# A change to a kernel

A Trainium2 kernel in raw Bass. Each change is traced through the code before it is run; then its result is given, and at the end why.

## The inputs

The reference program's inputs, by name, type and shape:

~~~text
L0_attn_x: float32 [4, 1024, 128]
L0_attn_Wq: float32 [16, 128, 64]
L0_attn_Wk: float32 [16, 128, 64]
L0_attn_Wv: float32 [16, 128, 64]
L0_attn_proj_w: float32 [128, 1024]
L0_attn_proj_b: float32 [128]
L0_ffn_gate_w: float32 [16, 128]
L0_ffn_gate_bias: float32 [16]
L0_ffn_Wg: float32 [16, 64, 128]
L0_ffn_Wu: float32 [16, 64, 128]
L0_ffn_Wd: float32 [16, 128, 64]
L0_ffn_Ws_g: float32 [128, 128]
L0_ffn_Ws_u: float32 [128, 128]
L0_ffn_Ws_d: float32 [128, 128]
L1_attn_norm_w: float32 [128]
L1_attn_skip_w: float32 [256, 128]
L1_attn_in_w: float32 [256, 128]
L1_attn_conv_w: float32 [256, 4]
L1_attn_conv_b: float32 [256]
L1_attn_wd1: float32 [64, 256]
L1_attn_wd2: float32 [256, 64]
L1_attn_wd2_b: float32 [256]
L1_attn_wb: float32 [16, 256]
L1_attn_wc: float32 [16, 256]
L1_attn_A_log: float32 [256, 16]
L1_attn_W_D: float32 [256]
L1_attn_out_w: float32 [128, 256]
L1_ffn_wr: float32 [128, 8]
L1_ffn_br: float32 [8]
L1_ffn_w1: float32 [8, 128, 512]
L1_ffn_b1: float32 [8, 512]
L1_ffn_w2: float32 [8, 512, 128]
L1_ffn_b2: float32 [8, 128]
~~~

## The kernel

This version passes the check below. Parts that the changes do not touch are left out, as marked.

~~~python
from contextlib import ExitStack
import numpy as np
import concourse.bass as bass
from concourse import mybir
ALU = mybir.AluOpType
ACT = mybir.ActivationFunctionType
AX = mybir.AxisListType
F32 = mybir.dt.float32
BF16 = mybir.dt.bfloat16
I32 = mybir.dt.int32
P = 128
B, S, E = 4, 1024, 128
NTOK = B * S
TILES = NTOK // P
EPS = 1e-5
HEADS, HD = 16, 64
GROUP_TOK = 64
POS = GROUP_TOK * HEADS
PT = POS // P
TT = GROUP_TOK // PT
PAIRS = HEADS // 2
PARTS = 3
MROWS = PARTS * PT
KAUG = HD + MROWS
class Chain:
    def __init__(self, eng, sem, base=0):
        self.eng, self.sem, self.base, self.n = eng, sem, base, 0
# ... lines 28 to 31 left out
def bc(ap, n):
    return ap.unsqueeze(len(ap.shape)).broadcast_to([*ap.shape, n])
def start_at_one(sp, *sems):
    for s in sems:
        sp.sem_inc(s, 1)
LN_CHUNKS = 4
CT = TILES // LN_CHUNKS
def layernorm_block(nc, tag, x, xT, half, ident, keep_norm, loads, xh=None, xl=None, splits=(), x_dram=None, rms_w=None, rows=None):
# ... lines 40 to 47 stand in the diff
        steps, var_ready, rstd_ready, norm_ready = sem("steps"), sem("var_ready"), sem("rstd_ready"), sem("norm_ready")
        turned, evicted, weights_loaded = sem("turned"), sem("evicted"), sem("weights_loaded")
        if xh is not None:
            high_ready, low_ready = sem("high_ready"), sem("low_ready")
        if x_dram is not None:
            x_loaded = [sem(f"x_loaded{c}") for c in range(LN_CHUNKS)]
# ... lines 54 to 59 stand in the diff
                for c in range(LN_CHUNKS):
                    sl = slice(c * CT, (c + 1) * CT)
                    sp.dma_start(x[:, sl], x_dram.rearrange("(t p) e -> p t e", p=P)[:, sl]).then_inc(x_loaded[c], 16)
            for dst, src in loads:
                sp.dma_start(dst, src).then_inc(weights_loaded, 16)
            sp.wait_ge(weights_loaded, 16 * len(loads))
# ... lines 66 to 97 stand in the diff
                dve.tensor_tensor(low, w, high, ALU.subtract).then_inc(low_ready, 1)
            for q in range(TILES // 4 if xl is not None else 0):
                dve.wait_ge(evicted, 2 * q + 2)
                sl = slice(q * 512, (q + 1) * 512)
# ... lines 102 to 112 stand in the diff
                pe.wait_ge(norm_ready, c + 1)
                for k in range(CT):
                    n = c * CT + k
                    if k % 4 == 0 and n >= 16:
                        pe.wait_ge(evicted, len(outs) * (n // 4 - 3))
                    pe.transpose(ps[:, (n // 4) % 4, (k % 4) * P:(k % 4 + 1) * P], xn[:, c % ring, k, :], ident[:]).then_inc(turned, 1)
        @block.scalar
        def _(act):
            if rms_w is not None:
                act.wait_ge(weights_loaded, 16 * len(loads))
            for q in range(TILES // 4):
                act.wait_ge(turned, 4 * q + 4)
                scale = 1.0 if rms_w is None else rms_w[:, 0:1]
                func = ACT.Copy if rms_w is None else ACT.Identity
                for dst in outs:
                    act.activation(dst[:, q * 512:(q + 1) * 512], ps[:, q % 4, :], func, scale=scale).then_inc(evicted, 1)
            act.wait_ge(weights_loaded, 16 * len(loads))
            for w, high, low in splits:
                act.activation(high, w, ACT.Copy).then_inc(high_ready, 1)
def attention_block(nc, xh, xl, wq, wk, wv, identb, mask_qk, mask_kq, row_mask, vd, od):
    with ExitStack() as ctx:
        sb = lambda n, s, d=F32: ctx.enter_context(nc.sbuf_tensor(f"at_{n}", s, d))
        sem = lambda n: ctx.enter_context(nc.semaphore(f"at_{n}"))
# ... lines 136 to 174 left out
        block = ctx.enter_context(nc.Block())
        SCORE_ORDER = [7, 6, 5, 4, 3, 2, 1, 0]
        MAX_ORDER = [7, 6, 5, 4, 0, 3, 2, 1]
        def pieces(order):
            cut = [(t, lo, min(t + 1, lo + 4)) for t in order for lo in range(0, t + 1, 4)]
# ... lines 180 to 185 left out
        def project(pe, what, tile, rows=None):
# ... lines 187 to 403 left out
        def upper_part(act, which, tile, before=None):
# ... lines 405 to 492 left out
def projection_block(nc, x, wp, bias, od, ident):
    with ExitStack() as ctx:
        sb = lambda n, s, d=F32: ctx.enter_context(nc.sbuf_tensor(f"pr_{n}", s, d))
        sem = lambda n: ctx.enter_context(nc.semaphore(f"pr_{n}"))
        KC = HEADS * HD // P
        o = sb("o", [P, 2, KC, P])
        oT = sb("oT", [P, 2, KC, P])
        psT = ctx.enter_context(nc.psum_tensor("pr_psT", [P, 2, KC * P], F32))
        psY = ctx.enter_context(nc.psum_tensor("pr_psY", [P, 2, 512], F32))
        loaded = [sem("loaded0"), sem("loaded1")]
        turned, o_turned, y_ps, added, biased = sem("turned"), sem("o_turned"), sem("y_ps"), sem("added"), sem("biased")
        block = ctx.enter_context(nc.Block())
        ROUNDS = TILES // 2
        @block.sync
        def _(sp):
            start_at_one(sp, added, turned, y_ps)
            with sp.Fori(0, ROUNDS) as r:
                for s in range(2):
                    sp.wait_ge(turned, 2 * r + 1)
                    sp.dma_start(o[:, s], od[bass.ds((2 * r + s) * P, P), :].rearrange("p (k c) -> p k c", c=P)).then_inc(loaded[s], 16)
            for s in range(2):
                sp.wait_ge(loaded[s], 16 * ROUNDS)
# ... lines 515 to 529 left out
        def _(act):
            with act.Fori(0, ROUNDS) as r:
                for s in range(2):
                    act.wait_ge(turned, 2 * r + s + 2)
                    act.wait_ge(y_ps, 2 * r + 1)
                    act.activation(oT[:, s], psT[:, s, :], ACT.Copy).then_inc(o_turned, 1)
        @block.vector
        def _(dve):
            dve.tensor_tensor(x[:], x[:], bias.unsqueeze(1).broadcast_to([P, TILES, E]), ALU.add).then_inc(biased, 1)
            dve.wait_ge(biased, 1)
            with dve.Fori(0, ROUNDS) as r:
                for s in range(2):
                    dve.wait_ge(y_ps, 2 * r + s + 2)
                    xt = x[:, bass.ds(2 * r + s, 1), :]
                    dve.tensor_tensor(xt, xt, psY[:, s:s + 1, 0:E], ALU.add).then_inc(added, 1)
# ... lines 545 to 551 left out
        step(dve.tensor_tensor(cnt[..., 0:n - d], cnt[..., 0:n - d], ge, ALU.subtract))
def split_parts(step, dve, parts, v, rest):
    step(dve.tensor_copy(parts[0], v))
    step(dve.tensor_tensor(rest, v, parts[0], ALU.subtract))
    step(dve.tensor_copy(parts[1], rest))
    step(dve.tensor_tensor(parts[2], rest, parts[1], ALU.subtract))
# ... lines 558 to 564 stand in the diff
    with ExitStack() as ctx:
        sb = lambda n, s, d=F32: ctx.enter_context(nc.sbuf_tensor(f"m0_{n}", s, d))
        sem = lambda n: ctx.enter_context(nc.semaphore(f"m0_{n}"))
        cwT = sb("cwT", [PARTS * NE, NTOK], BF16)
        with ExitStack() as rc:
            rb = lambda n, s, d=F32: rc.enter_context(nc.sbuf_tensor(f"r0_{n}", s, d))
# ... lines 571 to 576 left out
            logits, scored, steps, turned, evicted, parts_ready = (rc.enter_context(nc.semaphore(f"r0_{n}")) for n in (
# ... lines 578 to 580 left out
            def _(pe):
                for k in range(TILES):
                    ins = pe.matmul(psL[:, k, :], xT[:, k * P:(k + 1) * P], wgate[:], start=k == 0, stop=k == TILES - 1, skip_group_check=True)
                ins.then_inc(logits, 1)
                pe.wait_ge(parts_ready, 1)
                for k in range(TILES):
                    if k % 8 == 0 and k >= 32:
                        pe.wait_ge(evicted, k // 8 - 3)
                    out = psW[0:PARTS * NE, k // 8, :].bitcast(BF16)[:, (k % 8) * P:(k % 8 + 1) * P]
                    pe.transpose(out, parts[:, k].rearrange("p a b -> p (a b)"), identb).then_inc(turned, 1)
            @block.scalar
            def _(act):
                act.wait_ge(logits, 1)
                act.activation(scores[:], psL[:], ACT.Sigmoid).then_inc(scored, 1)
                for q in range(TILES // 8):
                    act.wait_ge(turned, 8 * q + 8)
                    act.activation(cwT[:, q * 1024:(q + 1) * 1024], psW[0:PARTS * NE, q, :].bitcast(BF16), ACT.Copy).then_inc(evicted, 1)
            @block.vector
            def _(dve):
# ... lines 600 to 622 left out
                step(dve.reciprocal(den[:], den[:]))
                step(dve.tensor_scalar(den[:], den[:], SCALE, None, ALU.mult))
                step(dve.tensor_tensor(v[:], v[:], bc(den[:], NE), ALU.mult))
                split_parts(step, dve, [parts[:, :, k, :] for k in range(PARTS)], v[:], t[:])
                dve.sem_inc(parts_ready, 1)
# ... lines 628 to 696 stand in the diff
    PAD = KW - 1
    with ExitStack() as ctx:
        sb = lambda n, s, d=F32: ctx.enter_context(nc.sbuf_tensor(f"mb_{n}", s, d))
        u = sb("u", [P, CH, NTOK])
        gate = sb("gate", [P, CH, NTOK])
# ... lines 702 to 704 left out
        with ExitStack() as c1:
            sb1 = lambda n, s, d=F32: c1.enter_context(nc.sbuf_tensor(f"mc_{n}", s, d))
            sem = lambda n: c1.enter_context(nc.semaphore(f"mc_{n}"))
            xin = sb1("xin", [P, CH, PAD + S])
            conv = sb1("conv", [P, 2, S])
            ps = c1.enter_context(nc.psum_tensor("mc_ps", [P, 2, CH, TB], F32))
# ... lines 711 to 715 left out
            def _(sp):
                start_at_one(sp, conv_ready, gate_ready, in_ready, u_ready)
            @block.tensor
            def _(pe):
                with pe.Fori(0, B) as b:
                    for h in range(2):
                        tok = xT[:, bass.ds(b * S + h * TB, TB)]
# ... lines 723 to 726 left out
                    for h in range(2):
                        tok = xT[:, bass.ds(b * S + h * TB, TB)]
# ... lines 729 to 767 left out
        with ExitStack() as c2:
            sb2 = lambda n, s, d=F32: c2.enter_context(nc.sbuf_tensor(f"md_{n}", s, d))
            sem = lambda n: c2.enter_context(nc.semaphore(f"md_{n}"))
# ... lines 771 to 779 left out
            def _(sp):
                start_at_one(sp, bc_steps, pos_ready, z1_ready, z2_ps, abs_ready)
# ... lines 782 to 846 left out
        with ExitStack() as c3:
            sb3 = lambda n, s, d=F32: c3.enter_context(nc.sbuf_tensor(f"ms_{n}", s, d))
            sem = lambda n: c3.enter_context(nc.semaphore(f"ms_{n}"))
# ... lines 850 to 861 left out
            def _(sp):
                for z in four:
                    sp.sem_inc(z, 4)
                sp.sem_inc(bc_out, 2)
                start_at_one(sp, ends)
# ... lines 867 to 888 left out
            def _(act):
# ... lines 890 to 894 left out
                with act.Fori(0, B) as b:
                    take_bc(b, 0, 0)
                    take_bc(b, 0, 1)
                    for w in range(UNITS):
# ... lines 899 to 901 left out
                        act.activation(decay[:, w % 2, :], delta[:, c, bass.ds(b * S, S)], ACT.Exp,
                                       scale=aneg[:, c, n:n + 1]).then_inc(decay_ready, 1)
# ... lines 904 to 906 left out
            def _(pool):
                with pool.Fori(0, B) as b:
                    pool.wait_ge(du_ready, b + 1)
                    for w in range(UNITS):
                        n, c = w // CH, w % CH
                        if c == 0:
                            pool.wait_ge(bc_out, 2 * (NS * b + n) + 3)
                        pool.wait_ge(state_ready, UNITS * b + w + 3)
                        pool.tensor_tensor(inject[:, w % 2, :], du[:, c, :], b_all[:, n % 2, :], ALU.mult).then_inc(inject_ready, 1)
# ... lines 916 to 943 left out
        with ExitStack() as c4:
            sem = lambda n: c4.enter_context(nc.semaphore(f"mo_{n}"))
            yT = c4.enter_context(nc.sbuf_tensor("mo_yT", [P, 2, TB], F32))
            psY = c4.enter_context(nc.psum_tensor("mo_psY", [P, 2, TB], F32))
            psT = c4.enter_context(nc.psum_tensor("mo_psT", [P, 2, TB], F32))
            y_ps, y_out, y_turned, added = (sem(n) for n in ("y_ps", "y_out", "y_turned", "added"))
            block = c4.enter_context(nc.Block())
            @block.sync
            def _(sp):
                start_at_one(sp, added, y_out, y_turned)
# ... lines 954 to 968 left out
            def _(act):
                with act.Fori(0, BLOCKS // 2) as r:
                    for s in range(2):
                        act.wait_ge(y_ps, 2 * r + s + 1)
                        act.wait_ge(y_turned, 2 * r + 1)
                        act.activation(yT[:, s, :], psY[:, s, :], ACT.Copy).then_inc(y_out, 1)
            @block.vector
            def _(dve):
                with dve.Fori(0, BLOCKS // 2) as r:
                    for s in range(2):
                        dve.wait_ge(y_turned, 2 * r + s + 2)
                        xt = x[:, bass.ds(BT * (2 * r + s), BT), :]
                        dve.tensor_tensor(xt, xt, psT[:, s, :].rearrange("p (t e) -> p t e", e=E), ALU.add).then_inc(added, 1)
# ... lines 982 to 986 left out
def moe1_block(nc, x, xT, rows, wr, br, lower8, upper, ones, numbers, b2, ident, w_rows, xs_d, ys_d, passed, out):
    NE, HC = 8, 4
    with ExitStack() as ctx:
        sb = lambda n, s, d=F32: ctx.enter_context(nc.sbuf_tensor(f"m1_{n}", s, d))
        sem = lambda n: ctx.enter_context(nc.semaphore(f"m1_{n}"))
        slot = sb("slot", [P, TILES], I32)
        w_row = sb("w_row", [P, SORTED + LOOKAHEAD], I32)
        with ExitStack() as rc:
# ... lines 995 to 999 left out
            tiles, ends, starts = (rb(n, [P, NE]) for n in ("tiles", "ends", "starts"))
            place, expert = rb("place", [P, TILES]), rb("expert", [P, SORTED + LOOKAHEAD])
            passed_ends = rb("passed_ends", [P, SORTED + LOOKAHEAD, NE])
            blank = rb("blank", [P, 8, E])
            psL = rc.enter_context(nc.psum_tensor("r1_psL", [P, TILES, NE], F32))
            psR = rc.enter_context(nc.psum_tensor("r1_psR", [P, 2, TILES, NE], F32))
            psW = rc.enter_context(nc.psum_tensor("r1_psW", [P, 2, 512], F32))
            psB = rc.enter_context(nc.psum_tensor("r1_psB", [P, 2, 512], F32))
            (logits, steps, turned, evicted, hot_ready, hotb_ready, counted, b2_ps, b2_added, blank_ready, blanked, slot_ready,
             sorted_) = (rc.enter_context(nc.semaphore(f"r1_{n}")) for n in (
                "logits", "steps", "turned", "evicted", "hot_ready", "hotb_ready", "counted", "b2_ps", "b2_added", "blank_ready",
                "blanked", "slot_ready", "sorted"))
            block = rc.enter_context(nc.Block())
            @block.sync
            def _(sp):
                sp.wait_ge(blank_ready, 1)
                for k in range(SORTED // 8):
                    sp.dma_start(xs_d[k * 8 * P:(k + 1) * 8 * P].rearrange("(t p) e -> p t e", p=P), blank[:]).then_inc(blanked, 16)
                sp.wait_ge(blanked, 16 * (SORTED // 8))
            @block.tensor
            def _(pe):
                for k in range(TILES):
                    ins = pe.matmul(psL[:, k, :], xT[:, k * P:(k + 1) * P], wr[:], start=k == 0, stop=k == TILES - 1, skip_group_check=True)
                ins.then_inc(logits, 1)
                pe.wait_ge(hotb_ready, 1)
                for k, m in enumerate((upper, ones)):
                    ins = pe.matmul(psR[:, k].rearrange("p t e -> p (t e)"), m, hot[:].rearrange("p t e -> p (t e)"),
                                    start=k == 0, stop=k == 1, skip_group_check=True)
                ins.then_inc(counted, 1)
                pe.wait_ge(hot_ready, 1)
                for q in range(TILES // 4 + 1):
                    if q < TILES // 4:
                        if q >= 2:
                            pe.wait_ge(evicted, q - 1)
                        for k in range(4):
                            ins = pe.transpose(psW[0:NE, q % 2, k * P:(k + 1) * P], v[:, 4 * q + k, :], ident[:])
                        ins.then_inc(turned, 1)
                    if q >= 1:
                        pe.wait_ge(evicted, q)
                        if q >= 3:
                            pe.wait_ge(b2_added, q - 2)
# ... lines 1041 to 1043 left out
                        ins.then_inc(b2_ps, 1)
            @block.scalar
            def _(act):
                for q in range(TILES // 4):
                    act.wait_ge(turned, q + 1)
                    act.activation(hotT[:, q * 512:(q + 1) * 512], psW[0:NE, q % 2, :], ACT.Copy).then_inc(evicted, 1)
            @block.vector
            def _(dve):
                step = Chain(dve, steps)
                dve.memset(blank[:], 0.0).then_inc(blank_ready, 1)
                dve.wait_ge(logits, 1)
                step(dve.tensor_tensor(v[:], psL[:], br.unsqueeze(1).broadcast_to([P, TILES, NE]), ALU.add))
                rank_steps(step, dve, cnt[:], t[:], v[:], NE, lower8)
                step(dve.tensor_scalar(v[:], cnt[:], 0.5, None, ALU.is_lt))
                dve.sem_inc(hot_ready, 1)
                step(dve.tensor_copy(hot[:], v[:]))
                dve.sem_inc(hotb_ready, 1)
                dve.wait_ge(counted, 1)
                restart, limits, tile_no, part_no = (numbers[:, a:b] for a, b in NUMBERS)
                step(dve.tensor_copy(total[:], psR[:, 1].rearrange("p t e -> p e t")))
                step(dve.tensor_tensor_scan(before[:].rearrange("p e t -> p (e t)"), restart, total[:].rearrange("p e t -> p (e t)"), 0.0,
                                            ALU.mult, ALU.add))
                step(dve.tensor_tensor(t[:].rearrange("p t e -> p (t e)").rearrange("p (e t) -> p e t", e=NE), bc(before[:, :, TILES - 1], TILES),
                                       limits.unsqueeze(1).broadcast_to([P, NE, TILES]), ALU.is_gt))
                step(dve.tensor_reduce(tiles[:], t[:].rearrange("p t e -> p (t e)").rearrange("p (e t) -> p e t", e=NE), AX.X, ALU.add))
                step(dve.tensor_tensor(before[:], before[:], total[:], ALU.subtract))
                step(dve.tensor_tensor_scan(ends[:], restart[:, 1:1 + NE], tiles[:], 0.0, ALU.mult, ALU.add))
                step(dve.tensor_tensor(starts[:], ends[:], tiles[:], ALU.subtract))
                step(dve.tensor_scalar(starts[:], starts[:], float(P), None, ALU.mult))
                step(dve.tensor_tensor(before[:], before[:], bc(starts[:], TILES), ALU.add))
                step(dve.tensor_tensor(t[:], psR[:, 0], before[:].rearrange("p e t -> p t e"), ALU.add))
                step(dve.tensor_tensor(t[:], t[:], v[:], ALU.mult))
                step(dve.tensor_reduce(place[:], t[:], AX.X, ALU.add))
                step(dve.tensor_copy(slot[:], place[:]))
                dve.sem_inc(slot_ready, 1)
                step(dve.tensor_tensor(passed_ends[:], ends[:].unsqueeze(1).broadcast_to([P, SORTED + LOOKAHEAD, NE]), bc(tile_no, NE), ALU.is_le))
                step(dve.tensor_reduce(expert[:], passed_ends[:], AX.X, ALU.add))
                step(dve.tensor_scalar(expert[:], expert[:], NE - 1.0, float(P), ALU.min, ALU.mult))
                step(dve.tensor_scalar(w_row[:], expert[:], part_no, None, ALU.add))
                for q in range(TILES // 4):
                    dve.wait_ge(b2_ps, q + 1)
                    xt = x[:, 4 * q:4 * q + 4, :]
                    dve.tensor_tensor(xt, xt, psB[:, q % 2, :].rearrange("p (t e) -> p t e", e=E), ALU.add).then_inc(b2_added, 1)
            @block.gpsimd
            def _(pool):
                pool.wait_ge(slot_ready, 1)
                pool.wait_ge(blanked, 16 * (SORTED // 8))
                for k in range(TILES):
                    pool.indirect_dma_start(xs_d[:], bass.IndirectOffsetOnAxis(ap=slot[:, k:k + 1], axis=0), rows[:, k, :],
                                            None).then_inc(sorted_, 16)
                pool.wait_ge(sorted_, 16 * TILES)
        TR = 8
        ROUNDS = SORTED // TR
        w = sb("w", [P, 4, ROW1])
# ... lines 1098 to 1100 left out
        hid = sb("hid", [P, 2, HC, P])
        yo = sb("yo", [P, 2, 4, E])
        psX, psH, psY = (ctx.enter_context(nc.psum_tensor(f"m1_{n}", [P, 2, 512], F32)) for n in ("psX", "psH", "psY"))
        x_loaded, y_stored = ([sem(f"{n}{h}") for h in range(2)] for n in ("x_loaded", "y_stored"))
        w_loaded = [sem(f"w_loaded{k}") for k in range(4)]
        xsT_ready, h_ps, hid_ready, y_ps, y_out = two = [sem(n) for n in ("xsT_ready", "h_ps", "hid_ready", "y_ps", "y_out")]
        x_ps, row_ready = sem("x_ps"), sem("row_ready")
        experts = ctx.enter_context(ExitStack())
        block = experts.enter_context(nc.Block())
        @block.sync
        def _(sp):
            start_at_one(sp, *two, *y_stored)
            start_at_one(sp, *two)
            sp.sem_inc(y_ps, 2)
            sp.sem_inc(x_ps, TR)
            with sp.Fori(0, ROUNDS) as r:
                for h in range(2):
                    sp.wait_ge(x_ps, TR * r + 4 * h + 4)
                    sp.dma_start(xin[:, h], xs_d[bass.ds((TR * r + 4 * h) * P, 4 * P), :].rearrange("(t p) e -> p t e", p=P)).then_inc(x_loaded[h], 16)
            for h in range(2):
                sp.wait_ge(x_loaded[h], 16 * ROUNDS)
        @block.gpsimd
        def _(pool):
            with pool.Fori(0, ROUNDS) as r:
                for s in range(TR):
                    j = TR * r + s
                    pool.wait_ge(row_ready, 2 * r + s // 4 + 1)
                    pool.wait_ge(y_ps, j + 1)
                    pool.sem_inc(passed, 1)
                    pool.indirect_dma_start(w[:, s % 4, :], None, w_rows[:], bass.IndirectOffsetOnAxis(ap=row_now[:, s // 4, s % 4:s % 4 + 1], axis=0)
                                            ).then_inc(w_loaded[s % 4], 16)
# ... lines 1132 to 1176 left out
        def _(dve):
# ... lines 1178 to 1181 left out
            def take_y(r, s):
                dve.wait_ge(y_ps, TR * r + s + 5)
                if s % 4 == 0:
                    dve.wait_ge(y_stored[s // 4], 16 * r + 1)
                dve.tensor_copy(yo[:, s // 4, s % 4, :], psY[:, s % 2, 0:E]).then_inc(y_out, 1)
# ... lines 1187 to 1190 left out
            with dve.Fori(0, ROUNDS) as r:
                take_x(r, 0)
                for s in range(TR):
                    if s + 1 < TR:
                        take_x(r, s + 1)
                    if s:
                        take_y(r, s - 1)
                    if s == 5:
                        set_rows(0, bass.ds(TR * r + TR, 4))
                take_y(r, TR - 1)
                set_rows(1, bass.ds(TR * r + TR + 4, 4))
        experts.close()
        with ExitStack() as fc:
            fetched = [fc.enter_context(nc.semaphore(f"f1_fetched{q}")) for q in range(4)]
            added, stored = (fc.enter_context(nc.semaphore(f"f1_{n}")) for n in ("added", "stored"))
            block = fc.enter_context(nc.Block())
            @block.gpsimd
            def _(pool):
                for k in range(TILES):
                    pool.indirect_dma_start(rows[:, k, :], None, ys_d[:], bass.IndirectOffsetOnAxis(ap=slot[:, k:k + 1], axis=0)
                                            ).then_inc(fetched[k // 8], 16)
            @block.vector
            def _(dve):
                for q in range(4):
                    dve.wait_ge(fetched[q], 128)
                    xt = x[:, 8 * q:8 * q + 8, :]
                    dve.tensor_tensor(xt, xt, rows[:, 8 * q:8 * q + 8, :], ALU.add).then_inc(added, 1)
            @block.sync
            def _(sp):
                for q in range(4):
                    sp.wait_ge(added, q + 1)
                    sp.dma_start(out[8 * q * P:(8 * q + 8) * P].rearrange("(t p) e -> p t e", p=P), x[:, 8 * q:8 * q + 8, :]).then_inc(stored, 16)
                sp.wait_ge(stored, 64)
def four_layers(nc, a, out):
    with ExitStack() as ctx:
        sb = lambda n, s, d=F32: ctx.enter_context(nc.sbuf_tensor(n, s, d))
        x = sb("x", [P, TILES, E])
        xT = sb("xT", [P, NTOK])
        ident = sb("ident", [P, P])
        identb = sb("identb", [P, P], BF16)
        half = sb("half", [P, CT])
        vd = nc.dram_tensor("v_by_token", [NTOK + P, HEADS * 2 * HD], BF16).ap()
        od = nc.dram_tensor("heads_out", [NTOK, HEADS * HD], F32).ap()
        xs_d, ys_d = (nc.dram_tensor(n, [SORTED * P, E], F32).ap() for n in ("sorted_in", "sorted_out"))
        const_ready = ctx.enter_context(nc.semaphore("const_ready"))
        const_loaded = ctx.enter_context(nc.semaphore("const_loaded"))
        passed = ctx.enter_context(nc.semaphore("passed"))
        with nc.Block() as block:
            @block.sync
            def _(sp):
                sp.dma_start(ident[:], a["ident"]).then_inc(const_loaded, 16)
                sp.dma_start(identb[:], a["identb"]).then_inc(const_loaded, 16)
                sp.wait_ge(const_loaded, 32)
            @block.vector
            def _(dve):
                dve.memset(half[:], -0.5).then_inc(const_ready, 1)
                dve.wait_ge(const_ready, 1)
# ... lines 1248 to 1250 left out
        def cut(c, w, names):
            parts = {n: [c.enter_context(nc.sbuf_tensor(f"w_{n}{k}", list(a[n].shape), BF16))[:] for k in "hl"] for n in names}
            return parts, [(w[n], *parts[n]) for n in names]
        with ExitStack() as c:
            w, loads = weights(c, ["wq", "wk", "wv", "mask_qk", "mask_kq", "row_mask", "wp", "bp"])
            p, splits = cut(c, w, ["wq", "wk", "wv"])
            xh, xl = (c.enter_context(nc.sbuf_tensor(n, [P, NTOK + 2 * P], BF16)) for n in ("xh", "xl"))
            layernorm_block(nc, "ln0", x, xT, half, ident, False, loads, xh, xl, splits, x_dram=a["L0_attn_x"])
            attention_block(nc, xh, xl, p["wq"], p["wk"], p["wv"], identb[:], w["mask_qk"], w["mask_kq"], w["row_mask"], vd, od)
            projection_block(nc, x, w["wp"], w["bp"], od, ident)
# ... lines 1261 to 1268 stand in the diff
            layernorm_block(nc, "ln2", x, xT, half, ident, True, loads, rms_w=w["norm_w"])
            mamba_block(nc, x, xT, *[w[n] for n in names], ident, passed)
        with ExitStack() as c:
            w, loads = weights(c, MOE1)
            rows = c.enter_context(nc.sbuf_tensor("rows", [P, TILES, E], F32))
            layernorm_block(nc, "ln3", x, xT, half, ident, False, loads, rows=rows)
            moe1_block(nc, x, xT, rows, *[w[n] for n in MOE1], ident, a["w_rows"], xs_d, ys_d, passed, out)
def host_constants():
# ... lines 1277 to 1281 left out
    rows = np.zeros((MROWS, PT, P), np.float32)
# ... lines 1283 to 1287 left out
    sel = np.zeros((3, 16, 8, P), np.float32)
# ... lines 1289 to 1296 left out
    sel = np.zeros((3, 32, 32, P), np.float32)
# ... lines 1298 to 1301 left out
def host_weights(d):
# ... lines 1303 to 1310 left out
    up = lambda we, ws: ca(np.concatenate([we.reshape(1024, E), ws]).reshape(9, P, E).transpose(2, 0, 1))
# ... lines 1312 to 1339 left out
~~~

## The check

Each version is built for the chip and then run in the instruction-level simulator with its race detector on. The run must end, and the outputs must be finite and agree with the reference within bounds. A version can fail by a data race, a semaphore race, a deadlock, NaN or inf, wrong values, a read of memory that it has not written, or a refusal by the build. The simulator fills memory that was never written with NaN and refuses most reads of bytes that still belong to an earlier tile.

## Change 1, to the kernel above

~~~diff
--- before.py
+++ after.py
@@ -40,8 +40,8 @@
     with ExitStack() as ctx:
         sb = lambda n, s, d=F32: ctx.enter_context(nc.sbuf_tensor(f"{tag}_{n}", s, d))
         sem = lambda n: ctx.enter_context(nc.semaphore(f"{tag}_{n}"))
-        ring = 2 if rows is None else LN_CHUNKS
-        xn = sb("xn", [P, 2, CT, E]) if rows is None else rows[:].rearrange("p (c t) e -> p c t e", c=LN_CHUNKS)
+        ring = 3 if rows is None else LN_CHUNKS
+        xn = sb("xn", [P, ring, CT, E]) if rows is None else rows[:].rearrange("p (c t) e -> p c t e", c=LN_CHUNKS)
         sq = sb("sq", [P, CT, E])
         st = sb("st", [P, 4, TILES])
         ps = ctx.enter_context(nc.psum_tensor(f"{tag}_ps", [P, 4, 512], F32))
@@ -54,6 +54,7 @@
         block = ctx.enter_context(nc.Block())
         rounds = 2 if rms_w is not None else 1
         outs = (xT,) if xh is None else (xT, xh)
+        variances = [(k - r, r) for k in range(LN_CHUNKS + rounds) for r in range(rounds) if 0 <= k - r < LN_CHUNKS]
         @block.sync
         def _(sp):
             if x_dram is not None:
@@ -66,32 +67,41 @@
         @block.vector
         def _(dve):
             step = Chain(dve, steps)
-            for c in range(LN_CHUNKS):
-                if x_dram is not None:
-                    dve.wait_ge(x_loaded[c], 16)
-                if c >= ring:
-                    dve.wait_ge(turned, (c - 1) * CT)
-                xc = x[:, c * CT:(c + 1) * CT, :]
+            part = lambda k, c: st[:, k, c * CT:(c + 1) * CT]
+            def moments(c, r):
                 y = xn[:, c % ring]
-                s0, s1, s2, s3 = (st[:, k, c * CT:(c + 1) * CT] for k in range(4))
-                step(dve.tensor_reduce(s0, xc, AX.X, ALU.add))
-                step(dve.tensor_scalar(s0, s0, -1.0 / E, None, ALU.mult))
-                step(dve.tensor_tensor(y, xc, bc(s0, E), ALU.add))
-                for r in range(rounds):
-                    step(dve.tensor_tensor(sq[:], y, y, ALU.mult))
-                    step(dve.tensor_reduce(s1, sq[:], AX.X, ALU.add))
-                    dve.tensor_scalar(s2, s1, 1.0 / E, EPS, ALU.mult, ALU.add).then_inc(var_ready, 1)
-                    dve.wait_ge(rstd_ready, c * rounds + r + 1)
-                    last = r == rounds - 1
-                    ins = dve.tensor_tensor(y, y, bc(s3, E), ALU.mult)
-                    if last:
-                        ins.then_inc(norm_ready, 1)
-                        dve.wait_ge(norm_ready, c + 1)
-                    else:
-                        step(ins)
-                    if r == 0 and keep_norm:
-                        step(dve.tensor_tensor(xc, xc, y, ALU.add))
-            for z in (xh, xl) if xh is not None else ():
+                if r == 0:
+                    if x_dram is not None:
+                        dve.wait_ge(x_loaded[c], 16)
+                    if c >= ring:
+                        dve.wait_ge(turned, (c - ring + 1) * CT)
+                    xc = x[:, c * CT:(c + 1) * CT, :]
+                    step(dve.tensor_reduce(part(0, c), xc, AX.X, ALU.add))
+                    step(dve.tensor_scalar(part(0, c), part(0, c), -1.0 / E, None, ALU.mult))
+                    step(dve.tensor_tensor(y, xc, bc(part(0, c), E), ALU.add))
+                step(dve.tensor_tensor(sq[:], y, y, ALU.mult))
+                step(dve.tensor_reduce(part(1, c), sq[:], AX.X, ALU.add))
+                dve.tensor_scalar(part(2, c), part(1, c), 1.0 / E, EPS, ALU.mult, ALU.add).then_inc(var_ready, 1)
+            def scale(c, r):
+                y = xn[:, c % ring]
+                dve.wait_ge(rstd_ready, variances.index((c, r)) + 1)
+                ins = dve.tensor_tensor(y, y, bc(part(3, c), E), ALU.mult)
+                if r == rounds - 1:
+                    ins.then_inc(norm_ready, 1)
+                    dve.wait_ge(norm_ready, c + 1)
+                else:
+                    step(ins)
+                if r == 0 and keep_norm:
+                    xc = x[:, c * CT:(c + 1) * CT, :]
+                    step(dve.tensor_tensor(xc, xc, y, ALU.add))
+            for k in range(LN_CHUNKS + rounds):
+                for r in range(rounds + 1):
+                    if 0 <= k - r < LN_CHUNKS:
+                        if r > 0:
+                            scale(k - r, r - 1)
+                        if r < rounds:
+                            moments(k - r, r)
+            for z in (xh, xl) if xh is not None and xh.shape[1] > NTOK else ():
                 dve.memset(z[:, NTOK:], 0.0).then_inc(low_ready, 1)
             for i, (w, high, low) in enumerate(splits):
                 dve.wait_ge(high_ready, i + 1)
@@ -102,11 +112,10 @@
                 dve.tensor_tensor(xl[:, sl], xT[:, sl], xh[:, sl], ALU.subtract).then_inc(low_ready, 1)
         @block.gpsimd
         def _(pool):
-            for c in range(LN_CHUNKS):
-                for r in range(rounds):
-                    pool.wait_ge(var_ready, c * rounds + r + 1)
-                    sl = slice(c * CT, (c + 1) * CT)
-                    pool.tensor_tensor(st[:, 3, sl], st[:, 2, sl], half[:, 0:CT], ALU.pow).then_inc(rstd_ready, 1)
+            for n, (c, r) in enumerate(variances):
+                pool.wait_ge(var_ready, n + 1)
+                sl = slice(c * CT, (c + 1) * CT)
+                pool.tensor_tensor(st[:, 3, sl], st[:, 2, sl], half[:, 0:CT], ALU.pow).then_inc(rstd_ready, 1)
         @block.tensor
         def _(pe):
             for c in range(LN_CHUNKS):
@@ -558,7 +567,7 @@
 TB = 512
 BLOCKS = NTOK // TB
 BT = TB // P
-def moe0_block(nc, x, xT, wgate, gbias, lower4, lower16, wg, wu, wd, sel, ident, identb):
+def moe0_block(nc, x, xT, xh, xl, wgate, gbias, lower4, lower16, wg, wu, wd, sel, ident, identb):
     NE, TOPK, SCALE = 16, 4, 2.5
     NP_ = NE // 2
     NC = NP_ + 1
@@ -628,69 +637,102 @@
         act_s = sb("silu", [P, 2, TB])
         prod = sb("prod", [P, TB])
         hid = sb("hid", [P, 2, TB])
-        yT = sb("yT", [P, 2, TB])
+        hid_h, hid_l = sb("hid_h", [P, 3, TB], BF16), sb("hid_l", [P, 3, TB], BF16)
+        yT = sb("yT", [P, TB])
         psG, psU, psC = (ctx.enter_context(nc.psum_tensor(f"m0_{n}", [P, 2, TB], F32)) for n in ("psG", "psU", "psC"))
         psY = ctx.enter_context(nc.psum_tensor("m0_psY", [P, TB], F32))
         psT = ctx.enter_context(nc.psum_tensor("m0_psT", [P, TB], F32))
-        up_ps, silu_ready, prod_ready, hid_ready, y_ps, y_out, y_turned, added = (sem(n) for n in (
-            "up_ps", "silu_ready", "prod_ready", "hid_ready", "y_ps", "y_out", "y_turned", "added"))
+        up_ps, silu_ready, prod_ready, hid_ready, high_ready, low_ready, y_ps, y_out, y_turned, added = (sem(n) for n in (
+            "up_ps", "silu_ready", "prod_ready", "hid_ready", "high_ready", "low_ready", "y_ps", "y_out", "y_turned", "added"))
         block = ctx.enter_context(nc.Block())
+        PAIRED = ((0, 0), (0, 1), (1, 0))
+        AHEAD = 2
         @block.sync
         def _(sp):
-            start_at_one(sp, added, hid_ready, prod_ready, y_out, y_ps, y_turned)
+            start_at_one(sp, silu_ready, prod_ready, hid_ready, low_ready, y_ps, y_out, y_turned, added)
+            start_at_one(sp, silu_ready, prod_ready, hid_ready, low_ready, y_ps)
+            start_at_one(sp, y_ps)
         @block.tensor
         def _(pe):
-            with pe.Fori(0, BLOCKS) as r:
-                tok = xT[:, bass.ds(r * TB, TB)]
-                for c in range(NC + 1):
-                    if c < NC:
-                        pe.wait_ge(hid_ready, NC * r + c) if c else pe.wait_ge(hid_ready, NC * r + 1)
-                        pe.matmul(psG[:, c % 2, :], wg[:, c, :], tok, start=True, stop=True)
-                        ins = pe.matmul(psU[:, c % 2, :], wu[:, c, :], tok, start=True, stop=True)
-                        if c < NP_:
-                            ins = pe.matmul(psC[:, c % 2, :], sel[:, c, :], cwT[:, bass.ds(r * TB, TB)], start=True, stop=True)
-                        ins.then_inc(up_ps, 1)
-                    if c == 0:
-                        pe.wait_ge(y_out, r + 1)
-                    else:
-                        pe.wait_ge(hid_ready, NC * r + c + 1)
-                        ins = pe.matmul(psY[:], wd[:, c - 1, :], hid[:, (c - 1) % 2, :], start=c == 1, stop=c == NC)
-                        ins.then_inc(y_ps, 1)
-                pe.wait_ge(y_out, r + 2)
-                pe.wait_ge(added, r + 1)
-                for k in range(BT):
-                    ins = pe.transpose(psT[:, k * P:(k + 1) * P], yT[:, 0, k * P:(k + 1) * P], ident[:])
-                ins.then_inc(y_turned, 1)
+            def up(r, c, k):
+                n, sl = NC * r + c, bass.ds(r * TB, TB)
+                pe.wait_ge(hid_ready, n + 1)
+                for ps, w in ((psG, wg), (psU, wu)):
+                    for a, b in PAIRED:
+                        ins = pe.matmul(ps[:, k, :], w[a][:, c, :], (xh, xl)[b][:, sl], start=a + b == 0, stop=a == 1)
+                if c < NP_:
+                    ins = pe.matmul(psC[:, k, :], sel[:, c, :], cwT[:, sl], start=True, stop=True)
+                ins.then_inc(up_ps, 1)
+            with pe.Fori(0, BLOCKS // 2) as r2:
+                for half in range(2):
+                    r = 2 * r2 + half
+                    for i in range(NC + AHEAD):
+                        if i < NC:
+                            up(r, i, (i + half) % 2)
+                        c = i - AHEAD
+                        if c >= 0:
+                            if c == 0:
+                                pe.wait_ge(y_out, r + 1)
+                            pe.wait_ge(low_ready, NC * r + c + 3)
+                            k = (c + half * NC) % 3
+                            for a, b in PAIRED:
+                                ins = pe.matmul(psY[:], wd[a][:, c, :], (hid_h, hid_l)[b][:, k, :], start=c == 0 and a + b == 0,
+                                                stop=c == NC - 1 and a == 1)
+                            ins.then_inc(y_ps, 1)
+                    pe.wait_ge(y_out, r + 2)
+                    pe.wait_ge(added, r + 1)
+                    for k in range(BT):
+                        ins = pe.transpose(psT[:, k * P:(k + 1) * P], yT[:, k * P:(k + 1) * P], ident[:])
+                    ins.then_inc(y_turned, 1)
         @block.scalar
         def _(act):
-            with act.Fori(0, BLOCKS) as r:
-                for c in range(NC):
-                    act.wait_ge(up_ps, NC * r + c + 1)
-                    act.wait_ge(prod_ready, NC * r + c) if c else act.wait_ge(prod_ready, NC * r + 1)
-                    act.activation(act_s[:, c % 2, :], psG[:, c % 2, :], ACT.Silu).then_inc(silu_ready, 1)
-                act.wait_ge(y_ps, NC * r + NC + 1)
-                act.wait_ge(y_turned, r + 1)
-                act.activation(yT[:, 0, :], psY[:], ACT.Copy).then_inc(y_out, 1)
+            with act.Fori(0, BLOCKS // 2) as r2:
+                for half in range(2):
+                    r = 2 * r2 + half
+                    for c in range(NC + 1):
+                        n = NC * r + c
+                        if c < NC:
+                            act.wait_ge(up_ps, n + 1)
+                            act.wait_ge(prod_ready, n + 1)
+                            act.activation(act_s[:, (c + half) % 2, :], psG[:, (c + half) % 2, :], ACT.Silu).then_inc(silu_ready, 1)
+                        if c:
+                            act.wait_ge(hid_ready, n + 2)
+                            act.wait_ge(y_ps, n)
+                            act.activation(hid_h[:, (c - 1 + half * NC) % 3, :], hid[:, (c - 1 + half) % 2, :], ACT.Copy).then_inc(high_ready, 1)
+                    act.wait_ge(y_ps, NC * r + NC + 3)
+                    act.wait_ge(y_turned, r + 1)
+                    act.activation(yT[:], psY[:], ACT.Copy).then_inc(y_out, 1)
+        @block.gpsimd
+        def _(pool):
+            with pool.Fori(0, BLOCKS // 2) as r2:
+                for half in range(2):
+                    for c in range(NC):
+                        n = NC * (2 * r2 + half) + c
+                        k = (c + half * NC) % 3
+                        pool.wait_ge(high_ready, n + 1)
+                        pool.wait_ge(y_ps, n + 1)
+                        pool.tensor_tensor(hid_l[:, k, :], hid[:, (c + half) % 2, :], hid_h[:, k, :], ALU.subtract).then_inc(low_ready, 1)
         @block.vector
         def _(dve):
-            with dve.Fori(0, BLOCKS) as r:
-                for c in range(NC):
-                    n = NC * r + c
-                    dve.wait_ge(silu_ready, n + 1)
-                    if c < NP_:
-                        dve.wait_ge(hid_ready, n + 1)
-                        dve.tensor_tensor(prod[:], act_s[:, c % 2, :], psU[:, c % 2, :], ALU.mult).then_inc(prod_ready, 1)
-                        dve.wait_ge(prod_ready, n + 2)
-                        dve.wait_ge(y_ps, n) if c else dve.wait_ge(y_ps, n + 1)
-                        dve.tensor_tensor(hid[:, c % 2, :], prod[:], psC[:, c % 2, :], ALU.mult).then_inc(hid_ready, 1)
-                    else:
-                        dve.wait_ge(y_ps, n)
-                        dve.tensor_tensor(hid[:, c % 2, :], act_s[:, c % 2, :], psU[:, c % 2, :], ALU.mult).then_inc(hid_ready, 1)
-                        dve.wait_ge(hid_ready, n + 2)
-                        dve.sem_inc(prod_ready, 1)
-                dve.wait_ge(y_turned, r + 2)
-                xt = x[:, bass.ds(BT * r, BT), :]
-                dve.tensor_tensor(xt, xt, psT[:].rearrange("p (t e) -> p t e", e=E), ALU.add).then_inc(added, 1)
+            with dve.Fori(0, BLOCKS // 2) as r2:
+                for half in range(2):
+                    r = 2 * r2 + half
+                    for c in range(NC):
+                        n, k = NC * r + c, (c + half) % 2
+                        dve.wait_ge(silu_ready, n + 3)
+                        dve.wait_ge(low_ready, n + 1)
+                        if c < NP_:
+                            dve.wait_ge(hid_ready, n + 2)
+                            dve.tensor_tensor(prod[:], act_s[:, k, :], psU[:, k, :], ALU.mult).then_inc(prod_ready, 1)
+                            dve.wait_ge(prod_ready, n + 3)
+                            dve.tensor_tensor(hid[:, k, :], prod[:], psC[:, k, :], ALU.mult).then_inc(hid_ready, 1)
+                        else:
+                            dve.tensor_tensor(hid[:, k, :], act_s[:, k, :], psU[:, k, :], ALU.mult).then_inc(hid_ready, 1)
+                            dve.wait_ge(hid_ready, n + 3)
+                            dve.sem_inc(prod_ready, 1)
+                    dve.wait_ge(y_turned, r + 2)
+                    xt = x[:, bass.ds(BT * r, BT), :]
+                    dve.tensor_tensor(xt, xt, psT[:].rearrange("p (t e) -> p t e", e=E), ALU.add).then_inc(added, 1)
 MAMBA = ["skip_w", "in_w", "conv_w", "conv_b", "wdbc", "wd2", "wd2_b", "a_log", "w_d", "out_w", "sel32", "ident"]
 def mamba_block(nc, x, xT, skip_w, in_w, conv_w, conv_b, wdbc, wd2, wd2_b, a_log, w_d, out_w, sel32, ident, passed):
     CH, NS, KW, RANK = 2, 16, 4, 64
@@ -1261,8 +1303,10 @@
         with ExitStack() as c:
             names = ["wgate", "gbias", "lower4", "lower16", "wg", "wu", "wd", "sel"]
             w, loads = weights(c, names)
-            layernorm_block(nc, "ln1", x, xT, half, ident, True, loads)
-            moe0_block(nc, x, xT, *[w[n] for n in names], ident, identb[:])
+            p, splits = cut(c, w, ["wg", "wu", "wd"])
+            xh, xl = (c.enter_context(nc.sbuf_tensor(f"m0_{n}", [P, NTOK], BF16)) for n in ("xh", "xl"))
+            layernorm_block(nc, "ln1", x, xT, half, ident, True, loads, xh=xh, xl=xl, splits=splits)
+            moe0_block(nc, x, xT, xh, xl, *[p.get(n, w[n]) for n in names], ident, identb[:])
         with ExitStack() as c:
             names = [n for n in MAMBA if n != "ident"]
             w, loads = weights(c, names + ["norm_w"])
~~~

### Trace

1. Hunks in order.
- Layernorm ring: `ring` 2 to 3, `xn` gets `ring` slots.
- `variances` lists (chunk, round) pairs.
- The Vector body becomes `moments` and `scale`, skewed by one chunk. The pad memset becomes conditional on the width of `xh`.
- GpSimd walks `variances`.
- `moe0_block` takes `xh`, `xl` and split weights. It gains `hid_h` and `hid_l` (3 slots, bf16), one `yT` slot, and `high_ready` and `low_ready`.
- Start values become silu, prod, hid and low 2, y_ps 3, and y_out, y_turned and added 1.
- All moe0 engine loops are rewritten, two blocks per trip. GpSimd is new there.
- The call site allocates six weight halves plus `xh` and `xl`.

2. Does the layernorm order match GpSimd's? With rounds=1 the Vector order is m0, m1, s0, m2, s1, m3, s2, s3, and `variances` is (0,0),(1,0),(2,0),(3,0). With rounds=2 the moments run (0,0); (1,0),(0,1); (2,0),(1,1); (3,0),(2,1); (3,1). The comprehension yields the same list, so `variances.index((c, r)) + 1` names the right increment.

3. Can `xn` slot 0 be overwritten early at c=3? `dve.wait_ge(turned, (c - ring + 1) * CT)` asks for 8, which is chunk 0 fully transposed. That needs norm_ready 1. With rounds=2, scale(0,1) is issued in trip k=2, before moments(3,0) in trip 3, so there is no cycle. With `rows`, ring is 4 and the wait never runs.

4. Statistics reuse: for (0,1), `part(2,0)` is rewritten after scale(0,0) waited on rstd_ready, so GpSimd has read it. GpSimd rewrites `st[:,3]` of chunk 0 only after the var_ready increment of moments(0,1). That increment follows the completed `step(ins)` of scale(0,0). `sq` is rewritten only after `step` of its reduction. These orders rest on semaphores.

5. Call site: `wg`, `wu` and `wd` are cut into [P,9,P] halves; each `p` entry is a list of two APs, so `w[a][:, c, :]` is valid. ScalarE writes `high` and Vector writes `low` in layernorm, before the block ends. `xh` is exactly NTOK wide and the memset is skipped, so no empty slice arises. `xh` is written through `outs`. `xl` waits on `evicted` 2q+2, which covers both copies of group q. Moe0 reads columns below NTOK only. SBUF growth is about 16 KiB for xh/xl, 13.5 KiB for the halves, and 6 KiB minus 2 KiB in the block. The visible total stays far from the limit. PSUM is 2+2+2+1+1 = 8 banks, as before.

6. Slots in moe0: NC=9, n=9r+c. The two-slot index `(c + half) % 2` is n%2 because 18 is even. The three-slot index `(c + half * NC) % 3` is n%3 because 18%3=0. Trip wrap: n=17 uses slots 1 and 2, n=18 uses 0 and 0.

7. PE `up`: `pe.wait_ge(hid_ready, n + 1)` with base 2 means hid through n-2 is done. n=0 needs 1, n=2 needs hid 0, and n=9 needs hid 7, the last user of slot 1 in psG, psU and psC. hid 7 itself follows silu 7, so ScalarE's read is covered. The middle products have start only at (0,0) and stop at (1,0), so each group clears once in its own bank.

8. ScalarE silu n: `prod_ready >= n+1`, base 2, gives prod through n-2, freeing act_s. The shared expert adds its count by `dve.sem_inc(prod_ready, 1)` after `wait_ge(hid_ready, n + 3)`, which is 9 hids plus base 2 at n=8. The Vector wait `silu_ready, n + 3` means silu n is complete.

9. High half of item m runs at c=m+1: `hid_ready >= m+3` proves hid m. `y_ps >= m+1` with base 3 proves PE finished item m-3, the old owner of slot m%3. GpSimd low n waits high n and the same y_ps value. Its operands are SBUF only, f32 and bf16 inputs with a bf16 output, so the GpSimd ban on PSUM is respected. Vector overwrites hid slot n%2 after `low_ready >= n+1`, which is low through n-2, itself after high n-2. PE reads both halves after `low_ready >= n+3`, that is, low n; high n follows through GpSimd.

10. Does the skew deadlock? PE: up0, up1, up2 (hid0), down0 (low0), up3 (hid1), down1. ScalarE: silu0, silu1, high0, silu2, high1. hid0 needs silu0 only, low0 needs high0, and hid2 needs low0. Last trips: i=9 gives down7, and i=10 gives down8 needing high8, which ScalarE issues at c=9. Then `y_ps >= 9r+12` proves all nine, yT is written, PE sees y_out r+2, transposes, and Vector sees y_turned r+2. Block r=1 starts at up 9 with hid 7 long done. No cycle appears; r=7 ends the same way.

11. psY and yT: down0 of block r waits y_out r+1, so the previous copy is out. yT has one slot, rewritten after `y_turned >= r+1`, which is the prior transpose. psT waits `added >= r+1`. ScalarE's psY read waits for all accumulation.

12. Start values come in separate increments. Can the engines overtake SP? Vector waits hid 2 before its first prod and hid increments, so those two semaphores are ordered behind SP. ScalarE's first silu increment waits for up_ps 1 and prod 1, neither of which proves SP's second silu increment, so it is not ordered with that increment. Yet silu 3 cannot come from one SP increment plus two silus, since silu1 needs prod 2, which SP adds after its second silu.

13. low_ready: GpSimd's first low needs y_ps 1 and high 1, neither of which proves SP's second low increment. Vector at n=1 waits low 2, which SP's second or GpSimd's first can meet. A missing start count only makes the wait stricter, and no data depends on which arrives. PE's low 3 is unambiguous, because low1 needs y_ps 2. That y_ps 2 can only be SP's second before PE's first, and it follows SP's second low. y_ps has the same looseness for SP's third increment. This is a formal exposure to the semaphore-race rule. The Trainium skill does not say how the detector weighs it.

14. Values: three of four high/low products are kept and the dropped low×low term is tiny. `hid_l` is hid minus its rounded high. The layernorm results are unchanged.

15. Weighing: buffer hazards, counts, space and operand legality all close. The riskiest new access is hid_h slot reuse, closed by `act.wait_ge(y_ps, n)`. The one open exposure is the start increments of low_ready and y_ps, unordered with GpSimd's and PE's first increments. It harms no data. A pass is the likelier forecast, with a semaphore race as the main alternative.

Verdict before the run: it passes the check (chance of passing: 66 in 100).

### Result

The version failed with a semaphore race.

~~~text
SemaphoreRace: Pool (I-4949) increments semaphore 174:m0_low_ready from 2 to 3 and is not ordered after DVE (I-5068)'s wait for it >= 2, which can be met by SP (I-4437) (incremented it to 2) and also by this update: on hardware the wait may pass after either.
~~~

## Trying a fix

Step 13 found this fault. Pool's update of `m0_low_ready` from 2 to 3 is low 0; DVE's wait for 2 is `low_ready, n + 1` at n=1, counting SP's second increment. `y_ps` has the same slip. Repair: one last `hid_ready` increment, gating PE behind every start count.

~~~diff
--- before.py
+++ after.py
@@ -650,7 +650,8 @@
         @block.sync
         def _(sp):
-            start_at_one(sp, silu_ready, prod_ready, hid_ready, low_ready, y_ps, y_out, y_turned, added)
-            start_at_one(sp, silu_ready, prod_ready, hid_ready, low_ready, y_ps)
+            start_at_one(sp, silu_ready, prod_ready, low_ready, y_ps, y_out, y_turned, added)
+            start_at_one(sp, silu_ready, prod_ready, low_ready, y_ps)
             start_at_one(sp, y_ps)
+            sp.sem_inc(hid_ready, 2)
         @block.tensor
         def _(pe):
~~~

PE's first `up` waits for `hid_ready`, which SP now raises last. ScalarE follows through `up_ps`, Vector through silu 0, GpSimd through `high_ready`, so every engine's first increment follows all start counts, including those of `low_ready` and `y_ps`. Every total is unchanged, and no wait blocks SP, so no new deadlock arises. The remaining risk is a later fault that this one hid, such as the two-round layernorm of `ln2` or the numerical bounds. Chance of passing: 86 in 100.

The patched version stopped with an error in the simulator.

~~~text
RuntimeError: Attempt to wait on semaphore #115 f1_added but uncleared and last updated by ln0_x_loaded3
~~~

### A second try, on top of the first

The semaphore race is gone; the run reaches the last blocks, and a fault it hid shows. The message says `f1_added` waits on number 115, last updated by `ln0_x_loaded3` and never cleared. `x_loaded3` is the last semaphore `ln0` opens, so its stack releases it first; likely the fresh numbers ran out and the oldest released one was handed out. Change 1 opened four more: `high_ready` and `low_ready` in `ln1`, because `xh` is passed, and the same two names in `moe0_block`. A repair has to take four allocations back. In `layernorm_block` nothing waits for `low_ready`, so Vector can count those writes on `steps`; ScalarE's splits follow its evictions and can continue the count of `evicted`. Dropping both names in `ln0` and `ln1` restores the old total.

~~~diff
--- before.py
+++ after.py
@@ -48,6 +48,4 @@
         steps, var_ready, rstd_ready, norm_ready = sem("steps"), sem("var_ready"), sem("rstd_ready"), sem("norm_ready")
         turned, evicted, weights_loaded = sem("turned"), sem("evicted"), sem("weights_loaded")
-        if xh is not None:
-            high_ready, low_ready = sem("high_ready"), sem("low_ready")
         if x_dram is not None:
             x_loaded = [sem(f"x_loaded{c}") for c in range(LN_CHUNKS)]
@@ -103,12 +101,12 @@
                             moments(k - r, r)
             for z in (xh, xl) if xh is not None and xh.shape[1] > NTOK else ():
-                dve.memset(z[:, NTOK:], 0.0).then_inc(low_ready, 1)
+                dve.memset(z[:, NTOK:], 0.0).then_inc(steps, 1)
             for i, (w, high, low) in enumerate(splits):
-                dve.wait_ge(high_ready, i + 1)
-                dve.tensor_tensor(low, w, high, ALU.subtract).then_inc(low_ready, 1)
+                dve.wait_ge(evicted, len(outs) * (TILES // 4) + i + 1)
+                dve.tensor_tensor(low, w, high, ALU.subtract).then_inc(steps, 1)
             for q in range(TILES // 4 if xl is not None else 0):
                 dve.wait_ge(evicted, 2 * q + 2)
                 sl = slice(q * 512, (q + 1) * 512)
-                dve.tensor_tensor(xl[:, sl], xT[:, sl], xh[:, sl], ALU.subtract).then_inc(low_ready, 1)
+                dve.tensor_tensor(xl[:, sl], xT[:, sl], xh[:, sl], ALU.subtract).then_inc(steps, 1)
         @block.gpsimd
         def _(pool):
@@ -138,5 +136,5 @@
             act.wait_ge(weights_loaded, 16 * len(loads))
             for w, high, low in splits:
-                act.activation(high, w, ACT.Copy).then_inc(high_ready, 1)
+                act.activation(high, w, ACT.Copy).then_inc(evicted, 1)
 def attention_block(nc, xh, xl, wq, wk, wv, identb, mask_qk, mask_kq, row_mask, vd, od):
     with ExitStack() as ctx:
~~~

Four allocations go, as many as change 1 added, so `f1_added` should get an unused number again. With two outputs and eight groups, `evicted` reaches 16 before the first split, and split `i` completes it at 17 + `i`; earlier waits are met by the same engine's earlier increments. Vector adds to `steps` only after its last `step`, so no chained wait counts them. What remains is the final comparison of values, which the run had not reached. Chance of passing: 89 in 100.

The patched version passed the check.

The first patch, a single hunk, was run alone and the race message went away; the second was run only on top of it, with its hunks together. Neither version was run on a chip. Both faults are cured. PE now starts behind all of SP's start counts, and `evicted` counts two kinds of ScalarE work. That the fresh numbers ran out stays an inference, since the allocator is not printed. The second try's sentence that a repair has to take four allocations back goes too far: four restore the old total, but if `f1_added` was the first to get a used number, two would do, for it and `f1_stored`. What that try says of chained waits rests on `Chain`, whose lines 28 to 31 are left out. `moe1_block` also raises start counts in pieces, which the check accepted.

## Why change 1 failed

The first rule: an increment that a wait did not count, and whose amount could meet the wait in place of a counted one, is safe only if it is ordered after the wait or after the increments that the wait counted. Pool's first one followed neither. Before the change each start count in `moe0_block` was a single increment, so none could be half delivered. By the code, a chip would lose no data here: hid slot 1 has no earlier reader at n=1, and a missing start count only makes later waits stricter. A chip was not run.

The second rule: a core has 256 hardware semaphores, as the Trainium skill's overview page says, and a released number still holds its count unless it is cleared. The load left 16 on that one. SP's `sp.wait_ge(added, q + 1)` asks for at most 4, so a kept count would have let the stores of `out` run before the additions. That is a fault of the data, not only of the checker.

The trace in hindsight. Step 13 found the very wait: "which SP's second or GpSimd's first can meet". It then set it aside because "no data depends on which arrives", and step 15 forecast a pass. It was assumed that the detector weighs harm, though the printed check lists a semaphore race as a failure in its own right.

The looseness named for `y_ps` is real as well. Pool's wait for 3 at n=2 can be met by SP's third increment, which step 13 names, or by PE's first, since PE waits only for `low_ready` 3. Pool's wait for 2 at n=1 is loose in the same way, so "That y_ps 2 can only be SP's second before PE's first" leaves out the case in which PE's first comes before SP's second. The conclusion about PE's wait for 3 still holds, because PE's first, if it comes before low 1, itself needs SP's second `low_ready` increment. The message does not report this looseness, and the patched version removes it by raising `hid_ready` last.

Step 5 counted SBUF and PSUM but not semaphores, of which the change opens four more; that, by the inference above, stopped the second run. It also left out 4 KiB of growth in `xn`, from two slots to three, which did not matter. Step 12's account of `silu_ready` holds.

To carry over. When several engines raise one semaphore, as with a start count raised in pieces, check for each wait that every increment it does not count is ordered after the wait or after the increments it counts. Under this checker an increment ordered after neither, by which the wait can also be met, fails even where the data is safe. Count the semaphores that a change opens as well as its memory: a number that is used again without a clear brings its old count along.
